# Batched cross-attention followed by a gated feed-forward layer with spline weights

A Trainium2 kernel in raw Bass, and a series of changes to it. Each change is traced through the code, then its result is given.

Every engine except sync runs the same list of stages, `attention_only` for batch 0, then a loop of `ffn(st, b, b + 1)`, then `ffn(st, B - 1)`, and each engine's `Stages` class fills in only the stages it takes part in. Setup builds the gate, up and down weights from spline tables: the tensor engine spreads window and jump values into PSUM banks, the vector engine multiplies them by residual tables into `prod2`, and gpsimd adds the pairs into `gu_r` and `d_r`. Inside the loop, the feed-forward part of batch b overlaps the attention part of batch b + 1, with projections, softmax, normalisation, `gate_up`, `activate` and `down` passing through eight PSUM banks. The sync engine loads inputs and stores `xres`. No order between engines exists except the semaphores, which count upward over all batches.

## The inputs

The reference program's inputs, by name, type and shape:

~~~text
x: float32 [4, 512, 512]
ctx_1024: float32 [4, 512, 256]
L0_xattn_Wq: float32 [128, 256]
L0_xattn_bq: float32 [128]
L0_xattn_Wk: float32 [128, 256]
L0_xattn_bk: float32 [128]
L0_ffn_gate_cp: float32 [8134]
L0_ffn_up_cp: float32 [8134]
L0_ffn_down_cp: float32 [8134]
~~~

## The kernel

This version passes the check below. Parts that the changes do not touch are left out, as marked.

~~~python
import numpy as np
import concourse.bass as bass
from concourse import mybir
from contextlib import ExitStack
BF16 = mybir.dt.np(mybir.dt.bfloat16)
B, TOK, HID, CTX, DK, INTER = 4, 512, 512, 256, 128, 2048
NCTRL = int(INTER * HID / 128.9)
STEP = (NCTRL - 1) / (INTER * HID - 1)
PERIOD = 1 / STEP
P = 128
NT = HID // P
CLS = 4
MT = INTER // P
G_NODES = 4 * CLS + 1
G_FN = 2 * G_NODES
G_K = 3 * G_FN
TAPS = 8
POWERS = 4
WROWS = TAPS * POWERS
D_EDGES = (0, 45, 73, 105, 138, 171, 202, 229, 266, 301, 327, 367, 399, 430, 458, 498, 526, 555, 593, 624, 655, 687,
           718, 744, 777, 813, 844, 875, 916, 942, 976, 1009, 1040, 1071, 1108, 1137, 1175, 1198, 1232, 1259, 1298,
           1327, 1364, 1391, 1430, 1460, 1489, 1519, 1552, 1585, 1617, 1649, 1684, 1719, 1753, 1785, 1814, 1848,
           1878, 1914, 1947, 1977, 2009, 2048)
D_CELLS = len(D_EDGES) - 1
D_NODES = len(D_EDGES)
D_LIVE = 64
D_FIRST = (68, None, 8, 38)
BLK = 48
SHIFT = 71
STRIP = CLS * BLK
ROOM = 256
PAIRS = MT // 2
RES = 2 * CLS + PAIRS
EARLY, FILL = 10, 3
HALF = 64
QUAD = 32
ORDER = [CLS * w + a for pair in ((1, 3), (0, 2)) for a in range(CLS) for w in pair]
GROUPS = (range(0, 8), range(8, 12), range(12, 16))
WIDTH = PERIOD / 4
S2, S3 = 256.0, 2048.0
EPS = 1e-5
def hermite(u):
    return 2 * u**3 - 3 * u**2 + 1, u**3 - 2 * u**2 + u, 3 * u**2 - 2 * u**3, u**3 - u**2
# ... lines 44 to 50 left out
TAP_VALUE = 0.5 * np.array([[0, -1, 2, -1], [2, 0, -5, 3], [0, 1, 4, -3], [0, 0, -1, 1]])
TAP_SLOPE = 0.5 * np.array([[-1, 4, -3, 0], [0, -10, 9, 0], [1, 8, -9, 0], [0, -2, 3, 0]]) * WIDTH * STEP
def node_taps(t):
    k = np.floor(t).astype(np.int64)
    f = (t - k)[..., None] ** np.arange(4)
    return control(k[..., None] + np.arange(-1, 3)), np.stack([f @ TAP_VALUE.T, f @ TAP_SLOPE.T], -2)
def control(k):
    return np.clip(k, 0, NCTRL - 1)
# ... lines 59 to 89 left out
def blocks(w):
    return D_FIRST[w] + np.arange(BLK) if D_FIRST[w] is not None else np.append(np.arange(BLK // 2), np.arange(P - BLK // 2, P))
def constants():
# ... lines 93 to 106 left out
    taps = np.stack([np.tile(control(knot[rows[a].ravel()] + np.arange(-2, TAPS - 2)[:, None]), (POWERS, 1)) for a in range(CLS)])
# ... lines 108 to 177 left out
    c["d_spread"] = np.tile(spread.reshape(HALF, INTER), (2, 1)).astype(BF16)
    c["d_r2"], c["d_r3"] = (r.reshape(P, MT * STRIP).astype(np.float16) for r in (r2, r3))
    return c, at, hidden, tiles
def xattn_spline_ffn_kernel(nc: bass.Bass, d, out: bass.AP):
    f32, f32r, bf16, fp16 = mybir.dt.float32, mybir.dt.float32r, mybir.dt.bfloat16, mybir.dt.float16
    ALU, ACT, AX = mybir.AluOpType, mybir.ActivationFunctionType, mybir.AxisListType
    ctx = ExitStack()
    with ctx:
        def sb(name, shape, dt, stack=ctx):
            return stack.enter_context(nc.sbuf_tensor(name, shape, dt))
        def sem(name):
            return ctx.enter_context(nc.semaphore(name))
# ... lines 190 to 255 left out
        def in_blocks(row, w):
            if D_FIRST[w] is None:
                return bass.AP(tensor=row.tensor, offset=row.offset,
                               ap=[list(row.ap[0]), [P, CLS], [P - BLK // 2, 2], [1, BLK // 2]])
            return row.rearrange("p (g n) -> p g n", g=CLS)[:, :, D_FIRST[w]:D_FIRST[w] + BLK]
        def pieces(dst, row, w):
            dst, row = (x.rearrange("p (g n) -> p g n", g=CLS) for x in (dst, row))
            if D_FIRST[w] is not None:
                return [(dst, row[:, :, D_FIRST[w]:D_FIRST[w] + BLK])]
            half = BLK // 2
            return [(dst[:, :, 0:half], row[:, :, 0:half]), (dst[:, :, half:BLK], row[:, :, P - half:P])]
        def in_tiles(psum):
            return psum[0:G_K, :].rearrange("p (w n) -> p w n", w=CLS)
        bank = [ctx.enter_context(nc.psum_tensor(f"bank{n}", [P, 512], f32)) for n in range(8)]
        gbank, ubank, obank = bank[0:2], bank[2:4], bank[0:4]
        zgbank, zdbank = bank[4], bank[5]
        basis_bank = (zgbank, zdbank)
        abank = bank[6:8]
        names = """wqk_in bqk_in ident_in basis_in ctx_in x_in xt_in gwin_in uwin_in pick_in power_in coef_in r_in rd_in dnode_in dbasis_in
            knot_in out_stored
            consts_set warm_set turn_set win_hi win_split power_done node_mm node_hi node_done
            jump_sums jump_k2 jump_c jump_d jump_hi jump_split res_mm res_mul res_done
            dtap_mul dtap_sum dv_hi dv_done
            qk_mm qk_done energy_mm max_done exp_done rinv_done prob_done pT_mm ph_done pl_done
            stats1 mv1_done ve1_done rstd1_done nmr_done xh_done xsplit_done xm_mm xm_scaled x1_added
            stats2 mv2_done ve2_done rstd2_done xn2_done xn2T_mm xn2t_copied xn2r_done
            x1_kept zp_mm zp_hi zp_done zg_mm zg_hi zg_done g_mm u_mm silu_done mult_done ih_done basis_mm odd_hi odd_done zd_hi zd_done
            out_mm out_added"""
        s = {n: sem(n) for n in names.split()}
        def first(b):
            return isinstance(b, int) and b == 0
        def attention_only(st):
            st.constants()
# ... lines 289 to 294 left out
            for r in range(2):
                st.residual(r)
            for t in range(3, 7):
                st.keep_warm(t)
            for r in range(2):
                st.spread(r)
            st.residual(2)
            st.keep_warm(7)
            st.residual(3)
            for t in range(8, 10):
                st.keep_warm(t)
# ... lines 306 to 343 left out
            for t in range(2):
                st.add_xm(0, t)
            st.residual(8)
            st.add_xm(0, 2)
            for r in range(9, 11):
                st.residual(r)
            st.spread(8)
            st.add_xm(0, 3)
            for r in range(11, 13):
                st.residual(r)
            for t in range(2):
                st.prob_t(0, t)
            st.spread(9)
            st.keep_warm(10)
            for t in range(2, 4):
                st.prob_t(0, t)
            for t in range(11, 13):
                st.keep_warm(t)
            st.cast_t(0, 0)
            st.residual(13)
            st.cast_t(0, 1)
            st.keep_warm(13)
            for t in range(3):
                st.xm(0, t)
            st.residual(14)
            st.xm(0, 3)
            st.residual(15)
            st.spread(10)
            st.keep_warm(14)
            st.spread(11)
            for t in range(15, 20):
                st.keep_warm(t)
            st.spread(12)
            st.norm_t(0, 0)
            st.cast_t(0, 2)
            st.norm_t(0, 1)
            st.spread(13)
            st.norm_t(0, 2)
            st.cast_t(0, 3)
            st.norm_t(0, 3)
            for r in range(14, 16):
                st.spread(r)
        def ffn(st, b, a=None):
            st.project(b)
            if a is not None:
                st.between(a)
            else:
                st.replicate(b)
            for m in range(4):
                st.activate(b, m)
            if a is not None:
                st.qk(a)
            for m in range(4):
# ... lines 397 to 399 left out
            for m in range(4, 8):
                st.activate(b, m)
                st.gate_up(b, m)
                st.round_inter(b, m)
            if a is not None:
                for t in range(2):
                    st.energy(a, t)
                    st.softmax(a, t)
            st.gate_up(b, 8)
            if a is not None:
                st.energy(a, 2)
                st.softmax(a, 2)
            st.gate_up(b, 9)
            if a is not None:
                st.energy(a, 3)
                st.softmax(a, 3)
# ... lines 416 to 452 left out
            st.round_inter(b, 15)
            if a is not None:
                st.split_prob(a, 3)
                st.split_x(a)
# ... lines 457 to 461 left out
            st.down(b, 1, range(0, 16))
            if a is not None:
                st.stats(a)
                for t in range(3):
# ... lines 466 to 469 left out
            st.down_split(b)
            if a is not None:
                for t in range(2, 4):
                    st.add_xm(a, t)
                st.xm(a, 3)
            st.down(b, 2, range(0, 16))
            for t in range(2):
                st.down_tail(b, t)
            st.down(b, 3, range(0, 16))
            if a is not None:
                st.cast_t(a, 0)
                st.norm_t(a, 0)
                for t in range(1, 3):
                    st.cast_t(a, t)
                st.norm_t(a, 1)
            st.down_tail(b, 2)
            if a is not None:
                for t in range(2, 4):
                    st.norm_t(a, t)
            st.down_tail(b, 3)
            if a is not None:
                st.cast_t(a, 3)
        def program(eng, st):
            attention_only(st)
            with eng.Fori(0, B - 1) as b:
                ffn(st, b, b + 1)
            ffn(st, B - 1)
        block = ctx.enter_context(nc.Block())
        @block.sync
        def _(sp):
            def load(dst, name, signal):
                sp.dma_start(dst, d[name]).then_inc(s[signal], 16)
            load(win[:, 0, HID // 2:HID], "g_win", "gwin_in")
            load(win[:, 0, 0:HID // 2], "g_node", "gwin_in")
            load(win[:, 1, 0:HID // 2], "u_node", "uwin_in")
            load(win[:, 1, HID // 2:HID], "u_win", "uwin_in")
            load(r3g[:], "g_r3", "r_in")
            load(masks[:], "ident", "ident_in")
            load(pick[:].rearrange("p k n -> p (k n)"), "g_pick", "pick_in")
            load(r2g[:], "g_r2", "r_in")
            load(power[:], "g_power", "power_in")
            load(wqk[:, 0], "wqT", "wqk_in")
            load(coef[:], "g_coef", "coef_in")
            load(wqk[:, 1], "wkT", "wqk_in")
            sp.dma_start(ctxT[:], d["ctxT"][0]).then_inc(s["ctx_in"], 16)
            load(bqk[:, 1:2], "bk", "bqk_in")
            load(bqk[:, 0:1], "bq", "bqk_in")
            sp.dma_start(x[:], d["x"][0]).then_inc(s["x_in"], 16)
            sp.dma_start(xT[:], d["xT"][0]).then_inc(s["xt_in"], 16)
            load(knots[:].rearrange("p w n -> p (w n)"), "d_knot", "knot_in")
            load(spread[:].rearrange("p m n -> p (m n)"), "d_spread", "knot_in")
            load(d_coef[:].rearrange("p k n -> p (k n)"), "d_coef", "dnode_in")
            load(g_basis[:].rearrange("p a n -> p (a n)"), "g_basis", "basis_in")
            load(d_u[:].rearrange("p m n -> p (m n)"), "d_basis", "dbasis_in")
            load(d_pt[:].rearrange("p k n -> p (k n)"), "d_node", "dnode_in")
            sp.wait_ge(s["res_mul"], 4 * CLS)
            load(rd2[:], "d_r2", "rd_in")
            load(rd3[:], "d_r3", "rd_in")
            def store(b, t):
                sp.wait_ge(s["out_added"], NT * b + t + 1)
                sp.dma_start(out[bass.ds(b, 1), t].rearrange("a p n -> (a p) n"), xres[:, t]).then_inc(s["out_stored"], 16)
            def fetch(src, b):
                return d[src][bass.ds(b, 1)].rearrange("a p t n -> (a p) t n")
            def batch(b, more):
                sp.wait_ge(s["xn2_done"], NT * (b + 1))
                sp.wait_ge(s["x1_kept"], b + 1)
                sp.dma_start(x[:], fetch("x", b + 1)).then_inc(s["x_in"], 16)
                sp.wait_ge(s["xn2T_mm"], NT * (b + 1))
                sp.dma_start(xT[:], fetch("xT", b + 1)).then_inc(s["xt_in"], 16)
                if more:
                    sp.wait_ge(s["qk_mm"], 2 * b + 4)
                    sp.dma_start(ctxT[:], fetch("ctxT", b + 2)).then_inc(s["ctx_in"], 16)
                for t in range(NT):
                    store(b, t)
            sp.wait_ge(s["qk_mm"], 2)
            sp.dma_start(ctxT[:], d["ctxT"][1]).then_inc(s["ctx_in"], 16)
            with sp.Fori(0, B - 2) as b:
                batch(b, True)
            batch(B - 2, False)
            for t in range(NT):
                store(B - 1, t)
            sp.wait_ge(s["out_stored"], 16 * NT * B + 1)
        @block.scalar
        def _(act):
            class Stages:
                def constants():
                    pass
                def keep_warm(i):
                    pass
                def split_windows(a):
                    act.wait_ge(s[("gwin_in", "uwin_in")[a]], 2 * 16)
                    nc.scalar.activation(win_h[:, a], win[:, a], ACT.Copy).then_inc(s["win_hi"], 1)
                def qk(b):
                    for n in range(2):
                        act.wait_ge(s["qk_mm"], 2 * b + n + 1)
                        if n == 0:
                            act.wait_ge(s["bqk_in"], 2 * 16)
                            if not (isinstance(b, int) and b == 0):
                                act.wait_ge(s["x1_added"], NT * b)
                        nc.scalar.activation(qk_[:, n], abank[n][:], ACT.Identity, bias=bqk[:, n:n + 1]).then_inc(s["qk_done"], 1)
                def stats(b):
                    pass
                def energy(b, t):
                    pass
                def softmax(b, t):
                    act.wait_ge(s["max_done"], NT * b + t + 1)
                    if t == 0 and not (isinstance(b, int) and b == 0):
                        act.wait_ge(s["zp_mm"], b)
                    nc.scalar.activation(prob[:, t], abank[t % 2][:], ACT.Exp, bias=nmax[:, t:t + 1],
                                         accum_out=rsum[:, t:t + 1]).then_inc(s["exp_done"], 1)
                def mean_shift(b):
                    pass
                def scale(b):
                    pass
                def spread(r):
                    pass
                def residual(r):
                    pass
                def prob_t(b, t):
                    pass
                def split_prob(b, t):
                    act.wait_ge(s["pT_mm"], NT * b + t + 1)
                    nc.scalar.activation(ph[:, t], abank[t % 2][:], ACT.Copy).then_inc(s["ph_done"], 1)
                def split_x(b):
                    act.wait_ge(s["xt_in"], 16 * (b + 1))
                    if not (isinstance(b, int) and b == 0):
                        act.wait_ge(s["u_mm"], MT * b)
                    nc.scalar.activation(xh[:], xT[:], ACT.Copy).then_inc(s["xh_done"], 1)
                def powers(a):
                    pass
                def node_weights(u):
                    n, a = u // CLS, u % CLS
                    act.wait_ge(s["node_mm"], u + 1)
                    nc.scalar.activation(gu_v[n][:, a:MT:CLS], in_tiles(bank[4 + u % 2]), ACT.Copy).then_inc(s["node_hi"], 1)
                def down_nodes():
                    act.wait_ge(s["dtap_sum"], 2)
                    nc.scalar.activation(d_v[:, 0], d_coef[:, 0], ACT.Copy).then_inc(s["dv_hi"], 1)
                def jump_inputs():
                    act.wait_ge(s["knot_in"], 32)
                    nc.scalar.activation(knots[:, 2], knots[:, 2], ACT.Copy, scale=0.75).then_inc(s["jump_k2"], 1)
                def jumps():
                    for k in range(2):
                        act.wait_ge(s["jump_d"], k + 1)
                        nc.scalar.activation(jump[k], (ja, jb)[k], ACT.Copy).then_inc(s["jump_hi"], 1)
                def turn():
                    act.wait_ge(s["ident_in"], 16)
                    nc.scalar.activation(turn_[:, QUAD:P], ident[:, 0:P - QUAD], ACT.Copy).then_inc(s["turn_set"], 1)
                    nc.scalar.activation(turn_[:, 0:QUAD], ident[:, P - QUAD:P], ACT.Copy).then_inc(s["turn_set"], 1)
                    nc.scalar.activation(thrice[:], masks[:, P + 3:], ACT.Copy).then_inc(s["turn_set"], 1)
                def xm(b, t):
                    pass
                def add_xm(b, t):
                    act.wait_ge(s["xm_mm"], NT * b + t + 1)
                    if t == 0:
                        act.wait_ge(s["nmr_done"], b + 1)
                    if t >= 2:
                        act.wait_ge(s["x1_added"], NT * b + t - 1)
                    nc.scalar.activation(xm_[:, t % 2], abank[t % 2][:], ACT.Identity, bias=nmr1[:, t:t + 1],
                                         scale=rstd1[:, t:t + 1]).then_inc(s["xm_scaled"], 1)
                def cast_t(b, t):
                    act.wait_ge(s["xn2T_mm"], NT * b + t + 1)
                    nc.scalar.activation(xn2T[:, t], abank[t % 2][:], ACT.Copy).then_inc(s["xn2t_copied"], 1)
                def norm_t(b, t):
                    pass
                def project(b):
                    act.wait_ge(s["zp_mm"], b + 1)
                    nc.scalar.activation(zp[:, 0], zgbank[:], ACT.Copy).then_inc(s["zp_hi"], 1)
                def between(b):
                    Stages.replicate(b - 1)
                def replicate(b):
                    act.wait_ge(s["zg_mm"], b + 1)
                    if isinstance(b, int) and b == 0 or not isinstance(b, int):
                        act.wait_ge(s["res_done"], RES)
                        act.wait_ge(s["dv_done"], 1)
                    nc.scalar.activation(zg[:], zgbank[0:G_K, :], ACT.Copy).then_inc(s["zg_hi"], 1)
                def gate_up(b, m):
                    pass
                def activate(b, m):
                    act.wait_ge(s["g_mm"], MT * b + m + 1)
                    nc.scalar.activation(inter[:, m], gbank[m % 2][:], ACT.Silu).then_inc(s["silu_done"], 1)
                def round_inter(b, m):
                    pass
                def down_basis(b, g):
                    pass
                def odd_split(b):
                    act.wait_ge(s["basis_mm"], len(GROUPS) * b + 1)
                    nc.scalar.activation(zd[:, 0], zgbank[:], ACT.Copy).then_inc(s["odd_hi"], 1)
                def odd_place(b):
                    pass
                def down_split(b):
                    act.wait_ge(s["basis_mm"], len(GROUPS) * (b + 1))
                    nc.scalar.activation(zd[:, 0], zdbank[:], ACT.Copy).then_inc(s["zd_hi"], 1)
                def down(b, t, tiles):
                    pass
                def down_tail(b, t):
                    pass
            qk_, xm_, turn_ = qk, xm, turn
            program(act, Stages)
        @block.vector
        def _(dve):
            V = nc.vector
            class Stages:
                def constants():
                    V.memset(warm[:], 1.0).then_inc(s["warm_set"], 1)
                    V.memset(eps[:], EPS)
                    V.memset(ones[:], 1.0).then_inc(s["out_stored"], 1)
                    V.memset(neghalf[:], -0.5).then_inc(s["consts_set"], 1)
                def keep_warm(i):
                    pass
                def split_windows(a):
                    if a == 0:
                        dve.wait_ge(s["ident_in"], 16)
                    dve.wait_ge(s["win_hi"], a + 1)
                    V.scalar_tensor_tensor(win_hl[:, a], win_h[:, a], g_winlow, win[:, a], ALU.mult, ALU.add).then_inc(s["win_split"], 1)
                def qk(b):
                    pass
                def stats(b):
                    dve.wait_ge(s["x_in"], 16 * (b + 1))
                    for t in range(NT):
                        last = V.bn_stats(bst1[:, t], x[:, t])
# ... lines 690 to 695 left out
                def mean_shift(b):
                    dve.wait_ge(s["rstd1_done"], b + 1)
                    V.scalar_tensor_tensor(nmr1[:], mv1[:, :, 0], -1.0, rstd1[:], ALU.mult, ALU.mult).then_inc(s["nmr_done"], 1)
                def energy(b, t):
                    pass
                def softmax(b, t):
                    dve.wait_ge(s["energy_mm"], NT * b + t + 1)
                    V.tensor_reduce(nmax[:, t:t + 1], abank[t % 2][:], AX.X, ALU.max, negate=True).then_inc(s["max_done"], 1)
                def scale(b):
                    dve.wait_ge(s["exp_done"], NT * (b + 1))
                    V.reciprocal(rinv[:], rsum[:]).then_inc(s["rinv_done"], 1)
                    dve.wait_ge(s["rinv_done"], b + 1)
                    for t in range(NT):
                        V.tensor_scalar(prob[:, t], prob[:, t], rinv[:, t:t + 1], None, ALU.mult).then_inc(s["prob_done"], 1)
                def spread(r):
                    pass
                def residual(r):
                    dve.wait_ge(s["res_mm"], r + 1)
                    if r == 0:
                        dve.wait_ge(s["r_in"], 32)
                    if r >= 2:
                        dve.wait_ge(s["res_done"], r - 1)
                    if r == 2 * CLS:
                        dve.wait_ge(s["rd_in"], 32)
                    n = r % CLS if r < 2 * CLS else r - 2 * CLS
                    for k, part in enumerate((r2g, r3g) if r < 2 * CLS else (rd2, rd3)):
                        width = HID if r < 2 * CLS else 2 * STRIP
                        V.tensor_tensor(prod2[:, r % 2, k, 0:width], bank[2 * (r % 2) + k][:, 0:width], part[:, n * width:(n + 1) * width], ALU.mult).then_inc(s["res_mul"], 1)
                def prob_t(b, t):
                    pass
                def split_prob(b, t):
                    dve.wait_ge(s["ph_done"], NT * b + t + 1)
                    V.tensor_tensor(pl[:, t], abank[t % 2][:], ph[:, t].bitcast(f32), ALU.subtract).then_inc(s["pl_done"], 1)
                def split_x(b):
                    dve.wait_ge(s["xh_done"], b + 1)
                    V.tensor_tensor(xl[:], xT[:], xh[:].bitcast(f32), ALU.subtract).then_inc(s["xsplit_done"], 1)
                def powers(a):
                    pass
# ... lines 734 to 738 left out
                def down_nodes():
# ... lines 740 to 744 left out
                    dve.wait_ge(s["dv_hi"], 1)
                    V.tensor_tensor(d_v[:, 1], d_coef[:, 0], d_v[:, 0].bitcast(f32), ALU.subtract).then_inc(s["dv_done"], 1)
                def jump_inputs():
                    pass
# ... lines 749 to 759 left out
                def turn():
                    pass
                def xm(b, t):
                    pass
# ... lines 764 to 767 left out
                    V.bn_stats(bst2[:, t], x[:, t]).then_inc(s["stats2"], 1)
                    dve.wait_ge(s["consts_set"], 1)
                    dve.wait_ge(s["stats2"], NT * b + t + 1)
                    V.bn_aggr(mv2[:, t], bst2[:, t]).then_inc(s["mv2_done"], 1)
                    if t:
                        normalise(b, t - 1)
                    if t == NT - 1:
                        normalise(b, t)
                def cast_t(b, t):
                    dve.wait_ge(s["xn2t_copied"], NT * b + t + 1)
                    V.tensor_copy(xn2r[:, t], xn2T[:, t]).then_inc(s["xn2r_done"], 1)
                def norm_t(b, t):
                    pass
                def project(b):
                    dve.wait_ge(s["zp_hi"], b + 1)
                    V.tensor_tensor(zp[:, 1], zgbank[:], zp[:, 0].bitcast(f32), ALU.subtract).then_inc(s["zp_done"], 1)
                def between(b):
                    Stages.replicate(b - 1)
                def replicate(b):
                    dve.wait_ge(s["zg_hi"], b + 1)
                    V.scalar_tensor_tensor(zg[:], zg[:].bitcast(f32), g_low[:, 0:1], zgbank[0:G_K, :], ALU.mult, ALU.add).then_inc(s["zg_done"], 1)
                def gate_up(b, m):
                    pass
                def activate(b, m):
                    dve.wait_ge(s["silu_done"], MT * b + m + 1)
                    dve.wait_ge(s["u_mm"], MT * b + m + 1)
                    V.tensor_tensor(inter[:, m], inter[:, m], ubank[m % 2][:], ALU.mult).then_inc(s["mult_done"], 1)
                def round_inter(b, m):
                    pass
                def down_basis(b, g):
                    pass
                def odd_split(b):
                    dve.wait_ge(s["odd_hi"], b + 1)
                    V.tensor_tensor(zd[:, 1], zgbank[:], zd[:, 0].bitcast(f32), ALU.subtract).then_inc(s["odd_done"], 1)
                def odd_place(b):
                    pass
                def down_split(b):
                    dve.wait_ge(s["zd_hi"], b + 1)
                    V.tensor_tensor(zd[:, 1], zdbank[:], zd[:, 0].bitcast(f32), ALU.subtract).then_inc(s["zd_done"], 1)
                def down(b, t, tiles):
                    pass
                def down_tail(b, t):
                    dve.wait_ge(s["out_mm"], NT * b + t + 1)
                    dve.wait_ge(s["x1_kept"], b + 1)
                    V.tensor_tensor(xres[:, t], xres[:, t], obank[t][:], ALU.add).then_inc(s["out_added"], 1)
            def normalise(b, t):
                dve.wait_ge(s["rstd2_done"], NT * b + t + 1)
                V.tensor_scalar(xn2[:, t], x[:, t], mv2[:, t, 0:1], rstd2[:, t:t + 1], ALU.subtract, ALU.mult).then_inc(s["xn2_done"], 1)
# ... lines 816 to 818 left out
        def _(pool):
            G = nc.gpsimd
            class Stages:
                def constants():
                    pass
                def keep_warm(i):
                    pass
                def split_windows(a):
                    pass
                def qk(b):
                    pass
# ... lines 830 to 835 left out
                def energy(b, t):
                    pass
                def softmax(b, t):
                    pass
                def mean_shift(b):
                    pass
                def scale(b):
                    pass
                def spread(r):
                    pass
                def residual(r):
                    pool.wait_ge(s["res_mul"], 2 * r + 2)
                    if r < 2 * CLS:
                        dst = gu_r[r // CLS][:, r % CLS]
                    else:
                        if r == 2 * CLS:
                            pool.wait_ge(s["node_mm"], 2 * CLS)
                        dst = d_r[:, 2 * (r - 2 * CLS):2 * (r - 2 * CLS) + 2].rearrange("p m n -> p (m n)")
                    width = HID if r < 2 * CLS else 2 * STRIP
                    G.tensor_tensor(dst, prod2[:, r % 2, 0, 0:width], prod2[:, r % 2, 1, 0:width], ALU.add).then_inc(s["res_done"], 1)
                def prob_t(b, t):
                    pass
                def split_prob(b, t):
                    pass
                def split_x(b):
                    pass
                def powers(a):
                    pool.wait_ge(s[("gwin_in", "uwin_in")[a]], 2 * 16)
                    pool.wait_ge(s["power_in"], 16)
                    G.tensor_tensor(weighted[:, a], power[:], win[:, a], ALU.mult).then_inc(s["power_done"], 1)
                def node_weights(u):
                    pass
                def down_nodes():
                    pool.wait_ge(s["dnode_in"], 32)
                    for k in range(4):
                        G.tensor_tensor(d_coef[:, k], d_coef[:, k], d_pt[:, k], ALU.mult).then_inc(s["dtap_mul"], 1)
# ... lines 872 to 880 left out
                def jumps():
                    pass
                def turn():
                    pass
                def xm(b, t):
                    pass
                def add_xm(b, t):
                    pool.wait_ge(s["mv2_done"], NT * b + t + 1)
                    G.tensor_tensor(ve2[:, t:t + 1], mv2[:, t, 1:2], eps[:, t:t + 1], ALU.add).then_inc(s["ve2_done"], 1)
                    pool.wait_ge(s["ve2_done"], NT * b + t + 1)
                    G.tensor_tensor(rstd2[:, t:t + 1], ve2[:, t:t + 1], neghalf[:, t:t + 1], ALU.pow).then_inc(s["rstd2_done"], 1)
                def cast_t(b, t):
                    pass
                def norm_t(b, t):
                    pass
                def project(b):
                    pool.wait_ge(s["res_done"], RES)
                    pool.wait_ge(s["dv_done"], 1)
                    pool.wait_ge(s["x1_added"], NT * (b + 1))
                    pool.wait_ge(s["out_stored"], 16 * NT * b + 1)
                    G.tensor_tensor(xres[:], x[:], ones[:].broadcast_to([P, NT, HID]), ALU.mult).then_inc(s["x1_kept"], 1)
                def between(b):
                    pass
                def replicate(b):
                    pass
                def gate_up(b, m):
                    pass
                def activate(b, m):
                    pass
                def round_inter(b, m):
                    pool.wait_ge(s["mult_done"], MT * b + m + 1)
                    G.tensor_tensor(ih[:, m], inter[:, m], ones[:, 0].broadcast_to([P, TOK]), ALU.mult).then_inc(s["ih_done"], 1)
                def down_basis(b, g):
                    pass
                def odd_split(b):
                    pass
                def odd_place(b):
                    pass
                def down_split(b):
                    pass
                def down(b, t, tiles):
                    pass
                def down_tail(b, t):
                    pass
            program(pool, Stages)
        @block.tensor
        def _(pe):
            mm = nc.tensor.matmul
            class Stages:
                def constants():
                    pe.wait_ge(s["warm_set"], 1)
                def keep_warm(i):
                    if i == EARLY:
                        pe.wait_ge(s["node_done"], 2 * CLS)
                    for _ in range(FILL):
                        mm(zdbank[:], warm[:, 0:P], warm[:], start=True, stop=True)
                def split_windows(a):
                    pass
                def qk(b):
                    if not isinstance(b, int) or b != 0:
                        pe.wait_ge(s["ctx_in"], 16 * (b + 1))
                    else:
                        pe.wait_ge(s["ctx_in"], 16)
                        pe.wait_ge(s["wqk_in"], 2 * 16)
                    pe.wait_ge(s["xn2t_copied"], NT * b)
                    for n in range(2):
# ... lines 947 to 951 left out
                def stats(b):
                    pass
# ... lines 954 to 959 left out
                def softmax(b, t):
                    pass
                def mean_shift(b):
                    pass
                def scale(b):
                    pass
                def residual(r):
                    pass
                def spread(r):
                    if r >= 2:
                        pe.wait_ge(s["res_mul"], 2 * (r - 1))
                    if r in (0, CLS):
                        pe.wait_ge(s["win_split"], r // CLS + 1)
                    if r == 0:
                        pe.wait_ge(s["pick_in"], 16)
                    if r == 2 * CLS:
                        pe.wait_ge(s["jump_split"], 2)
                    for k in range(2):
                        dst = bank[2 * (r % 2) + k]
                        if r < 2 * CLS:
                            c = slice(r % CLS * WROWS, (r % CLS + 1) * WROWS)
                            last = mm(dst[:], pick[c, k], win_hl[c, r // CLS], start=True, stop=True)
                        else:
                            for n in range(2):
                                m = 2 * (r - 2 * CLS) + n
                                for part, row in pieces(dst[:, n * STRIP:(n + 1) * STRIP], jump[k], m // CLS):
                                    last = mm(part, spread_[:, m], row, start=True, stop=True)
                    last.then_inc(s["res_mm"], 1)
                def prob_t(b, t):
                    if t == 0:
                        pe.wait_ge(s["ident_in"], 16)
                        pe.wait_ge(s["prob_done"], NT * (b + 1))
                    if t >= 2:
# ... lines 993 to 996 left out
                def split_prob(b, t):
                    pass
                def split_x(b):
                    pass
                def powers(a):
                    pass
                def node_weights(u):
                    n, a = u // CLS, u % CLS
                    if u == 0:
                        pe.wait_ge(s["coef_in"], 16)
                    if a == 0:
                        pe.wait_ge(s["power_done"], n + 1)
# ... lines 1009 to 1012 left out
                def down_nodes():
                    pass
                def jump_inputs():
                    pass
                def jumps():
                    pass
                def turn():
                    pass
                def xm(b, t):
                    if t == 0:
                        pe.wait_ge(s["xsplit_done"], b + 1)
                        pe.wait_ge(s["pl_done"], NT * (b + 1))
                    if t >= 2:
                        pe.wait_ge(s["xm_scaled"], NT * b + t - 1)
                    c = slice(t * P, (t + 1) * P)
                    for n in range(NT):
                        mm(abank[t % 2][:], xh[:, n, c], ph[:, n], start=n == 0, stop=False)
                        mm(abank[t % 2][:], xh[:, n, c], pl[:, n], start=False, stop=False)
                        last = mm(abank[t % 2][:], xl[:, n, c], ph[:, n], start=False, stop=n == NT - 1)
                    last.then_inc(s["xm_mm"], 1)
                def add_xm(b, t):
                    pass
                def norm_t(b, t):
                    if t == 0:
                        pe.wait_ge(s["xn2_done"], NT * (b + 1))
                        pe.wait_ge(s["xm_scaled"], NT * (b + 1))
                    if t >= 2:
                        pe.wait_ge(s["xn2t_copied"], NT * b + t - 1)
                    for l in range(NT):
                        last = nc.tensor.transpose(abank[t % 2][:, l * P:(l + 1) * P], xn2[:, l, t * P:(t + 1) * P], ident)
                    last.then_inc(s["xn2T_mm"], 1)
                def cast_t(b, t):
                    pass
                def project(b):
                    pe.wait_ge(s["xn2t_copied"], NT * (b + 1))
                    pe.wait_ge(s["node_done"], 2 * CLS)
                    pe.wait_ge(s["basis_in"], 16)
                    for a in range(CLS):
                        last = mm(zgbank[a * QUAD:(a + 1) * QUAD], g_basis[:, a], xn2T[:, a], start=True, stop=True, skip_group_check=True)
                    last.then_inc(s["zp_mm"], 1)
                def between(b):
                    pass
                def replicate(b):
                    pe.wait_ge(s["turn_set"], 3)
                    pe.wait_ge(s["zp_done"], b + 1)
                    for z in range(2):
                        last = mm(zgbank[0:G_K, :], thrice[:], zp[:, z], start=z == 0, stop=z == 1)
                    last.then_inc(s["zg_mm"], 1)
                def gate_up(b, m):
                    i = ORDER[m]
                    w, a = i // CLS, i % CLS
                    if m == 0:
                        pe.wait_ge(s["zg_done"], b + 1)
                        pe.wait_ge(s["xn2r_done"], NT * (b + 1))
                        pe.wait_ge(s["res_done"], RES)
                        pe.wait_ge(s["dv_done"], 1)
                    for n, (dst, read, done) in enumerate(((gbank, "silu_done", "g_mm"), (ubank, "mult_done", "u_mm"))):
                        if m >= 2:
                            pe.wait_ge(s[read], MT * b + m - 1)
                        mm(dst[m % 2][:], gu_r[n][:, a, w * P:(w + 1) * P], xn2r[:, a], start=True, stop=False)
                        mm(dst[m % 2][:], gu_v[n][:, i], zg[:], start=False, stop=True).then_inc(s[done], 1)
                def activate(b, m):
                    pass
                def round_inter(b, m):
                    pass
                def down_basis(b, g):
                    if g == 0:
                        pe.wait_ge(s["dbasis_in"], 16)
                    if g == 1:
                        pe.wait_ge(s["zd_done"], b)
                    pe.wait_ge(s["mult_done"], MT * b + GROUPS[g][-1] + 1)
                    dst = basis_bank[g > 0]
                    for m in GROUPS[g]:
                        half = slice(m % 2 * HALF, (m % 2 + 1) * HALF)
                        last = mm(dst[half], d_u[:, ORDER[m]], inter[:, m], start=m % (MT // 2) < 2, stop=m % (MT // 2) >= MT // 2 - 2, skip_group_check=True)
                    last.then_inc(s["basis_mm"], 1)
                def odd_split(b):
                    pass
# ... lines 1091 to 1095 left out
                def down_split(b):
                    pass
                def down(b, t, tiles):
                    if t == 0:
                        if tiles[0] == 0:
                            pe.wait_ge(s["silu_done"], MT * b + MT - 1)
                        pe.wait_ge(s["ih_done"], MT * b + tiles[-1] + 1)
                    if t == 1:
                        pe.wait_ge(s["mult_done"], MT * (b + 1))
                    for m in tiles:
                        i = ORDER[m]
                        mm(in_blocks(obank[t][:], i // CLS), ih[:, m, t * P:(t + 1) * P], d_r[:, i], start=m == 0, stop=False, skip_group_check=True)
                def down_tail(b, t):
                    if t == 0:
                        pe.wait_ge(s["zd_done"], b + 1)
                    for z, v in ((0, 0), (0, 1), (1, 0)):
                        last = mm(obank[t][:], zd[:, z, t * P:(t + 1) * P], d_v[:, v], start=False, stop=(z, v) == (1, 0), skip_group_check=True)
                    last.then_inc(s["out_mm"], 1)
            qk_, spread_, turn_ = qk, spread, turn
            program(pe, Stages)
def kernel(x, ctx_1024, L0_xattn_Wq, L0_xattn_bq, L0_xattn_Wk, L0_xattn_bk, L0_ffn_gate_cp, L0_ffn_up_cp, L0_ffn_down_cp):
# ... lines 1117 to 1122 left out
    def tiled(a):
        return a.reshape(*a.shape[:-2], -1, P, a.shape[-1]).swapaxes(-3, -2)
# ... lines 1125 to 1132 left out
    d = {k[3:]: nc.dram_tensor(k, v.shape, mybir.dt.from_np(v.dtype), kind="ExternalInput").ap() for k, v in arrays.items()}
    out = nc.dram_tensor("out", (B, NT, P, HID), mybir.dt.float32, kind="ExternalOutput").ap()
# ... lines 1135 to 1139 left out
~~~

## The check

Each version is built for the chip and then run in the instruction-level simulator with its race detector on. The run must end, and the outputs must be finite and agree with the reference within bounds. A version can fail by a data race (a PSUM bank conflict among them), a semaphore race, a deadlock, NaN or inf, wrong values, a read of memory that it has not written, or a refusal by the build. The simulator fills memory that was never written with NaN and refuses most reads of bytes that still belong to an earlier tile.

## Change 1, to the kernel above

This one passes the check and is taken as given; a later change starts from it.

~~~diff
--- before.py
+++ after.py
@@ -271,7 +271,7 @@
         zgbank, zdbank = bank[4], bank[5]
         basis_bank = (zgbank, zdbank)
         abank = bank[6:8]
-        names = """wqk_in bqk_in ident_in basis_in ctx_in x_in xt_in gwin_in uwin_in pick_in power_in coef_in r_in rd_in dnode_in dbasis_in
+        names = """wqk_in bqk_in ident_in basis_in ctx_in x_in xt_in gwin_in uwin_in pick_in power_in coef_in r_in r_rest_in rd_in dnode_in dbasis_in
             knot_in out_stored
             consts_set warm_set turn_set win_hi win_split power_done node_mm node_hi node_done
             jump_sums jump_k2 jump_c jump_d jump_hi jump_split res_mm res_mul res_done
@@ -360,14 +360,15 @@
             for t in range(11, 13):
                 st.keep_warm(t)
             st.cast_t(0, 0)
+            st.round_t(0, 0)
             st.residual(13)
             st.cast_t(0, 1)
+            st.round_t(0, 1)
             st.keep_warm(13)
             for t in range(3):
                 st.xm(0, t)
             st.residual(14)
             st.xm(0, 3)
-            st.residual(15)
             st.spread(10)
             st.keep_warm(14)
             st.spread(11)
@@ -383,8 +384,11 @@
             st.norm_t(0, 3)
             for r in range(14, 16):
                 st.spread(r)
+            st.project(0)
+            for t in range(2, 4):
+                st.round_t(0, t)
+            st.residual(15)
         def ffn(st, b, a=None):
-            st.project(b)
             if a is not None:
                 st.between(a)
             else:
@@ -478,9 +482,11 @@
             st.down(b, 3, range(0, 16))
             if a is not None:
                 st.cast_t(a, 0)
+                st.round_t(a, 0)
                 st.norm_t(a, 0)
                 for t in range(1, 3):
                     st.cast_t(a, t)
+                    st.round_t(a, t)
                 st.norm_t(a, 1)
             st.down_tail(b, 2)
             if a is not None:
@@ -489,6 +495,8 @@
             st.down_tail(b, 3)
             if a is not None:
                 st.cast_t(a, 3)
+                st.round_t(a, 3)
+                st.project(a)
         def program(eng, st):
             attention_only(st)
             with eng.Fori(0, B - 1) as b:
@@ -501,12 +509,13 @@
                 sp.dma_start(dst, d[name]).then_inc(s[signal], 16)
             load(win[:, 0, HID // 2:HID], "g_win", "gwin_in")
             load(win[:, 0, 0:HID // 2], "g_node", "gwin_in")
+            load(masks[:], "ident", "ident_in")
+            load(pick[:].rearrange("p k n -> p (k n)"), "g_pick", "pick_in")
             load(win[:, 1, 0:HID // 2], "u_node", "uwin_in")
             load(win[:, 1, HID // 2:HID], "u_win", "uwin_in")
-            load(r3g[:], "g_r3", "r_in")
-            load(masks[:], "ident", "ident_in")
-            load(pick[:].rearrange("p k n -> p (k n)"), "g_pick", "pick_in")
-            load(r2g[:], "g_r2", "r_in")
+            for half, signal in ((slice(0, INTER // 2), "r_in"), (slice(INTER // 2, INTER), "r_rest_in")):
+                for table, name in ((r2g, "g_r2"), (r3g, "g_r3")):
+                    sp.dma_start(table[:, half], d[name][:, half]).then_inc(s[signal], 16)
             load(power[:], "g_power", "power_in")
             load(wqk[:, 0], "wqT", "wqk_in")
             load(coef[:], "g_coef", "coef_in")
@@ -626,6 +635,8 @@
                         act.wait_ge(s["x1_added"], NT * b + t - 1)
                     nc.scalar.activation(xm_[:, t % 2], abank[t % 2][:], ACT.Identity, bias=nmr1[:, t:t + 1],
                                          scale=rstd1[:, t:t + 1]).then_inc(s["xm_scaled"], 1)
+                def round_t(b, t):
+                    pass
                 def cast_t(b, t):
                     act.wait_ge(s["xn2T_mm"], NT * b + t + 1)
                     nc.scalar.activation(xn2T[:, t], abank[t % 2][:], ACT.Copy).then_inc(s["xn2t_copied"], 1)
@@ -774,6 +785,8 @@
                     if t == NT - 1:
                         normalise(b, t)
                 def cast_t(b, t):
+                    pass
+                def round_t(b, t):
                     dve.wait_ge(s["xn2t_copied"], NT * b + t + 1)
                     V.tensor_copy(xn2r[:, t], xn2T[:, t]).then_inc(s["xn2r_done"], 1)
                 def norm_t(b, t):
@@ -889,20 +902,22 @@
                     G.tensor_tensor(ve2[:, t:t + 1], mv2[:, t, 1:2], eps[:, t:t + 1], ALU.add).then_inc(s["ve2_done"], 1)
                     pool.wait_ge(s["ve2_done"], NT * b + t + 1)
                     G.tensor_tensor(rstd2[:, t:t + 1], ve2[:, t:t + 1], neghalf[:, t:t + 1], ALU.pow).then_inc(s["rstd2_done"], 1)
+                def round_t(b, t):
+                    pass
                 def cast_t(b, t):
                     pass
                 def norm_t(b, t):
                     pass
                 def project(b):
+                    pass
+                def between(b):
+                    Stages.replicate(b - 1)
+                def replicate(b):
                     pool.wait_ge(s["res_done"], RES)
                     pool.wait_ge(s["dv_done"], 1)
                     pool.wait_ge(s["x1_added"], NT * (b + 1))
                     pool.wait_ge(s["out_stored"], 16 * NT * b + 1)
                     G.tensor_tensor(xres[:], x[:], ones[:].broadcast_to([P, NT, HID]), ALU.mult).then_inc(s["x1_kept"], 1)
-                def between(b):
-                    pass
-                def replicate(b):
-                    pass
                 def gate_up(b, m):
                     pass
                 def activate(b, m):
@@ -1041,6 +1056,8 @@
                     for l in range(NT):
                         last = nc.tensor.transpose(abank[t % 2][:, l * P:(l + 1) * P], xn2[:, l, t * P:(t + 1) * P], ident)
                     last.then_inc(s["xn2T_mm"], 1)
+                def round_t(b, t):
+                    pass
                 def cast_t(b, t):
                     pass
                 def project(b):
@@ -1063,8 +1080,10 @@
                     w, a = i // CLS, i % CLS
                     if m == 0:
                         pe.wait_ge(s["zg_done"], b + 1)
-                        pe.wait_ge(s["xn2r_done"], NT * (b + 1))
-                        pe.wait_ge(s["res_done"], RES)
+                        pe.wait_ge(s["res_mul"], 2 * RES)
+                        pe.wait_ge(s["res_done"], 2 * CLS)
+                    if m in (0, 2, 4, 6):
+                        pe.wait_ge(s["xn2r_done"], NT * b + a + 1)
                         pe.wait_ge(s["dv_done"], 1)
                     for n, (dst, read, done) in enumerate(((gbank, "silu_done", "g_mm"), (ubank, "mult_done", "u_mm"))):
                         if m >= 2:
~~~

## Change 2, on top of change 1

This one passes the check and is taken as given; some later changes start from it.

~~~diff
--- before.py
+++ after.py
@@ -649,9 +649,6 @@
                     Stages.replicate(b - 1)
                 def replicate(b):
                     act.wait_ge(s["zg_mm"], b + 1)
-                    if isinstance(b, int) and b == 0 or not isinstance(b, int):
-                        act.wait_ge(s["res_done"], RES)
-                        act.wait_ge(s["dv_done"], 1)
                     nc.scalar.activation(zg[:], zgbank[0:G_K, :], ACT.Copy).then_inc(s["zg_hi"], 1)
                 def gate_up(b, m):
                     pass
@@ -722,8 +719,8 @@
                     pass
                 def residual(r):
                     dve.wait_ge(s["res_mm"], r + 1)
-                    if r == 0:
-                        dve.wait_ge(s["r_in"], 32)
+                    if r in (0, 2):
+                        dve.wait_ge(s[("r_in", "r_rest_in")[r // 2]], 32)
                     if r >= 2:
                         dve.wait_ge(s["res_done"], r - 1)
                     if r == 2 * CLS:
~~~

## Change 3, to the kernel above

~~~diff
--- before.py
+++ after.py
@@ -1041,6 +1041,8 @@
                     for l in range(NT):
                         last = nc.tensor.transpose(abank[t % 2][:, l * P:(l + 1) * P], xn2[:, l, t * P:(t + 1) * P], ident)
                     last.then_inc(s["xn2T_mm"], 1)
+                def round_t(b, t):
+                    pass
                 def cast_t(b, t):
                     pass
                 def project(b):
@@ -1063,8 +1065,10 @@
                     w, a = i // CLS, i % CLS
                     if m == 0:
                         pe.wait_ge(s["zg_done"], b + 1)
-                        pe.wait_ge(s["xn2r_done"], NT * (b + 1))
-                        pe.wait_ge(s["res_done"], RES)
+                        pe.wait_ge(s["res_mul"], 2 * RES)
+                        pe.wait_ge(s["res_done"], 2 * CLS)
+                    if m in (0, 2, 4, 6):
+                        pe.wait_ge(s["xn2r_done"], NT * b + a + 1)
                         pe.wait_ge(s["dv_done"], 1)
                     for n, (dst, read, done) in enumerate(((gbank, "silu_done", "g_mm"), (ubank, "mult_done", "u_mm"))):
                         if m >= 2:
~~~

This change gives the tensor engine an empty round_t and replaces gate_up's full waits on xn2r_done and res_done with per-tile xn2r_done waits, res_mul at 2 * RES and res_done at 2 * CLS. Two things are to be checked: whether each xn2r tile is written before the matmul that first reads it, and whether d_r is complete when down reads it.

`ORDER` begins 4, 12, 5, 13, 6, 14, 7, 15, so `a` is 0, 0, 1, 1, 2, 2, 3, 3 for m 0 to 7. The waits at m 0, 2, 4 and 6 ask for `NT * b + 1` up to `NT * b + 4`. The vector engine raises `xn2r_done` once per `cast_t(b, t)`, on completing the copy into `xn2r[:, t]`, with t rising from 0 to 3 in each batch, and its queue is strict FIFO. A count of `NT * b + a + 1` therefore means that tiles 0 to a are written, and m 8 to 15 follow the wait for all four.

Adds r 0 to 7 fill `gu_r`, covered by `2 * CLS` = 8, and 32 multiplies release banks 0 to 3. Adds r 8 to 15 fill `d_r`. The scalar engine's `replicate` still executes `act.wait_ge(s["res_done"], RES)` before writing `zg`. That write leads through `zg_hi` to `zg_done`, which `gate_up` awaits at m 0, so all sixteen adds precede `gate_up`, and `d_r` is complete before `down` follows it.

Verdict: it passes the check.

Result: the version passed the check.

## Change 4, on top of change 2

~~~diff
--- before.py
+++ after.py
@@ -906,15 +906,15 @@
                 def norm_t(b, t):
                     pass
                 def project(b):
-                    pass
-                def between(b):
-                    Stages.replicate(b - 1)
-                def replicate(b):
                     pool.wait_ge(s["res_done"], RES)
                     pool.wait_ge(s["dv_done"], 1)
                     pool.wait_ge(s["x1_added"], NT * (b + 1))
                     pool.wait_ge(s["out_stored"], 16 * NT * b + 1)
                     G.tensor_tensor(xres[:], x[:], ones[:].broadcast_to([P, NT, HID]), ALU.mult).then_inc(s["x1_kept"], 1)
+                def between(b):
+                    pass
+                def replicate(b):
+                    pass
                 def gate_up(b, m):
                     pass
                 def activate(b, m):
~~~

This change moves the gpsimd copy of x into xres, with its four waits, from replicate back to project and leaves between and replicate empty there. Two things are to be checked: whether res_done can reach RES when gpsimd waits for it in project(0), and whether the out_stored count that project(a) awaits can be reached at the end of a loop iteration.

`attention_only` ends with `st.project(0)`, two `round_t` calls and then `st.residual(15)`. On gpsimd each `residual` raises `res_done` by one, so r 0 to 14 give 15 and the sixteenth increment belongs to `residual(15)`. `project(0)` now waits for `RES` = 2 * 4 + 8 = 16 ahead of that call in the same stream. The gpsimd stream stops there with the count at 15.

`project(a)` at the end of iteration b waits for `out_stored` at `16 * NT * (b + 1) + 1`. Batch b's four stores need `out_added` from `down_tail`, which precedes that point, so this count could be reached.

The circle closes at the first place. `x1_kept` stays 0, so the sync engine's `batch` stops before fetching `xT` for batch 1. The scalar engine's `split_x(1)` then lacks `xt_in` at 32, and the vector engine lacks `xh_done` behind it. No `round_inter` runs, so `ih_done` stays 0 and the tensor engine stops in `down`. Nothing left running can release gpsimd: a deadlock.

Verdict: it deadlocks.

Result: the version deadlocked.

~~~text
DeadlockException: Deadlock detected!
simulate(): machine quiescent with 30 timeline(s) still parked — deadlock:
  core 0 I-1637: parked on DeviceAcquire { device: Engine { engine: PE, component: WAIT_STAGE }, role: OTHER, parts: DeviceParts { mask: 65535, mode: 0 } }
  core 0 I-1637: parked on SemWait { wait: SyncWait { sync_type: semaphore, id: 180, ant_name: Some("ih_done"), wait_mode: sem_ge_reg, wait_value: None, wait_reg: Some("PE_tmp_1599") }, receive_overhead_ns: 29 }
  core 0 I-1638: parked on DeviceAcquire { device: Engine { engine: PE, component: WAIT_STAGE }, role: OTHER, parts: DeviceParts { mask: 65535, mode: 0 } }
  core 0 I-1639: parked on DeviceAcquire { device: Engine { engine: PE, component: WAIT_STAGE }, role: OTHER, parts: DeviceParts { mask: 65535, mode: 0 } }
[cut]
~~~

## Change 5, on top of change 2

~~~diff
--- before.py
+++ after.py
@@ -360,15 +360,14 @@
             for t in range(11, 13):
                 st.keep_warm(t)
             st.cast_t(0, 0)
-            st.round_t(0, 0)
             st.residual(13)
             st.cast_t(0, 1)
-            st.round_t(0, 1)
             st.keep_warm(13)
             for t in range(3):
                 st.xm(0, t)
             st.residual(14)
             st.xm(0, 3)
+            st.residual(15)
             st.spread(10)
             st.keep_warm(14)
             st.spread(11)
~~~

This change removes round_t(0, 0) and round_t(0, 1) from attention_only and adds a call of residual(15) after xm(0, 3). Two things are to be checked: whether all four xn2r tiles of batch 0 are written and counted in xn2r_done before gate_up needs them, and whether the calls of residual(15) keep prod2, res_mul and res_done consistent across vector and gpsimd.

Batch 0 now calls `round_t` only for t 2 and 3, after `project(0)`. `xn2r[:, 0]` and `xn2r[:, 1]` are never written for it, and `xn2r_done` reaches 2. `gate_up(0, m)` waits for 1 and 2 at m 0 and 2, where it would read those missing tiles, and for 3 at m 4, which batch 0 cannot supply.

`residual(15)` is called twice. The vector engine's first call brings `res_mul` to 32 and its second to 34. On gpsimd both calls wait for `2 * r + 2` = 32, so the second add needs only the first call's products. Both write `d_r[:, 14:16]`. The waits order the second add only behind the adds of r 0 to 13, through the vector engine's `res_done` wait at 14.

The two `d_r` writes are therefore a data race. It is met first, because every gpsimd stage between the calls is `pass`, while `gate_up` still needs `zg_done`. On a chip each Q7 core repeats its own partitions in order, so that write alone is harmless, but the short `xn2r_done` would hang.

Verdict: it fails with a data race.

Result: the version failed with a data race.

~~~text
RaceCondition: Single-core race (core 0)
WRITE(d_r) without proper synchronization with prior op WRITE(d_r) which is Pool instruction #41, but this WRITE is only synchronized with Pool instructions through #39.
Prior Instruction I-995 :  PL TensorTensor wait:S[res_mul]>=32 out=[dt.float32r@d_r_set+2688:[[3072, 128], [1, 384]]] in=[dt.float32@prod2_set+1024:[[2048, 128], [1, 384]], dt.float32@prod2_set+1536:[[2048, 128], [1, 384]]] op=AluOpType.add  update:S[res_done]++1
Current Instruction I-997 :  PL TensorTensor wait:S[res_mul]>=32 out=[dt.float32r@d_r_set+2688:[[3072, 128], [1, 384]]] in=[dt.float32@prod2_set+1024:[[2048, 128], [1, 384]], dt.float32@prod2_set+1536:[[2048, 128], [1, 384]]] op=AluOpType.add  update:S[res_done]++1
~~~
